# Masked attention pooling over key sequences with a two-layer scoring network

A Trainium2 kernel in raw Bass, and a series of changes to it. Each change is traced through the code, then its result is given.

The kernel handles 2048 queries as 128 tiles of 16 rows, in groups of four, and works through 136 software-pipelined steps unrolled on every engine. The sync engine loads keys into ten slots, the vector engine transposes them in four pieces, the GpSimd engine builds per-query weights in `weff`, and the tensor engine computes the hidden layer into `hP`. The scalar and vector engines form the leaky activation in a ring of three `act` buffers, and `second_layer` accumulates a group's scores in `scoreP`. After four tiles `mask_scores` and the scalar engine's exponential run the softmax, the probabilities are rearranged through `probs_dram`, and `pool_keys` with `add_parts` forms the weighted sums six steps behind. Explicit semaphore counts order every hand-over, and each engine's program is one in-order stream.

## The reference

~~~python
import numpy as np
import jax
import jax.numpy as jnp
def _softmax(x, axis=-1):
    return jax.nn.softmax(x, axis=axis)
def _gelu(x):
    return jax.nn.gelu(x, approximate=True)
def _silu(x):
    return jax.nn.silu(x)
def _sigmoid(x):
    return jax.nn.sigmoid(x)
def _layernorm(x, axis=-1, eps=1e-05):
    m = jnp.mean(x, axis=axis, keepdims=True)
    v = jnp.var(x, axis=axis, keepdims=True)
    return (x - m) / jnp.sqrt(v + eps)
def _scatter_add(tgt, idx, src, axis=0):
    return tgt.at[idx].add(src)
def _segment_sum(src, seg, n):
    return jax.ops.segment_sum(src, seg, n)
kernel_name = 'mk_rec_standalone_d1_rec_r8_ef249e'
def setup_inputs(seed: int=0):
    np.random.seed(seed)
    _w = jnp.asarray
    def _rec_inputs():
        import jax
        import jax.numpy as jnp
        _rk = jax.random.key(seed)
        r_q = -9.80646e-05 + 1.00041 * jax.random.normal(jax.random.fold_in(_rk, 1), (2048, 128), jnp.float32)
        r_k = -9.97791e-05 + 0.999858 * jax.random.normal(jax.random.fold_in(_rk, 2), (2048, 200, 128), jnp.float32)
        r_mask = jax.random.randint(jax.random.fold_in(_rk, 3), (2048, 200), 0, 2, jnp.int32)
        return (r_q, r_k, r_mask)
    r_q, r_k, r_mask = _rec_inputs()
    def _L0_rec_setup():
        import jax, jax.numpy as jnp
        import numpy as np
        B, L, D, H = (512, 200, 128, 64)
        NEG = -1000000000.0
        key = jax.random.key(seed)
        ks = jax.random.split(key, 6)
        q = jax.random.normal(ks[0], (B, D), dtype=jnp.float32)
        k = jax.random.normal(ks[1], (B, L, D), dtype=jnp.float32)
        mask = jax.random.randint(ks[2], (B, L), 0, 2, dtype=jnp.int32)
        W1 = jax.random.normal(ks[3], (4 * D, H), dtype=jnp.float32) * (1.0 / np.sqrt(4 * D))
        b1 = jnp.zeros((H,), dtype=jnp.float32)
        alpha = jnp.full((1,), 0.25, dtype=jnp.float32)
        W2 = jax.random.normal(ks[4], (H, 1), dtype=jnp.float32) * (1.0 / np.sqrt(H))
        b2 = jnp.zeros((1,), dtype=jnp.float32)
        return {'q': q, 'k': k, 'mask': mask, 'W1': W1, 'b1': b1, 'alpha': alpha, 'W2': W2, 'b2': b2}
    _L0_rec_all = _L0_rec_setup()
    _L0_rec_in = {k: v for k, v in _L0_rec_all.items() if k in ('W1', 'b1', 'alpha', 'W2', 'b2')}
    del _L0_rec_all
    return {'r_q': r_q, 'r_k': r_k, 'r_mask': r_mask, 'L0_rec_W1': _L0_rec_in['W1'], 'L0_rec_b1': _L0_rec_in['b1'], 'L0_rec_alpha': _L0_rec_in['alpha'], 'L0_rec_W2': _L0_rec_in['W2'], 'L0_rec_b2': _L0_rec_in['b2']}
def reference(r_q, r_k, r_mask, L0_rec_W1, L0_rec_b1, L0_rec_alpha, L0_rec_W2, L0_rec_b2):
    import jax
    import jax.numpy as jnp
    def _L0_rec_ref(q, k, mask, W1, b1, alpha, W2, b2):
        import jax, jax.numpy as jnp
        import numpy as np
        B, L, D, H = (512, 200, 128, 64)
        NEG = -1000000000.0
        qe = jnp.broadcast_to(q[:, None, :], k.shape)
        feat = jnp.concatenate([qe, k, qe - k, qe * k], axis=-1)
        h = feat @ W1 + b1
        h = jnp.where(h >= 0, h, alpha[0] * h)
        a = (h @ W2 + b2)[..., 0]
        a = jnp.where(mask == 0, jnp.float32(NEG), a)
        w = jax.nn.softmax(a, axis=-1)
        return jnp.einsum('bl,bld->bd', w, k)
    y = _L0_rec_ref(r_q, r_k, r_mask, L0_rec_W1, L0_rec_b1, L0_rec_alpha, L0_rec_W2, L0_rec_b2)
    return y
_drawn_inputs = setup_inputs
def setup_inputs(seed=0):
    import zlib
    import numpy as np
    out = dict(_drawn_inputs(seed))
    spreads = {'L0_rec_b1': (0.0, 0.275)}
    factors = {}
    for name, (base, spread) in spreads.items():
        noise = np.random.default_rng([zlib.crc32(name.encode()), seed]).standard_normal(out[name].shape)
        drawn = base * np.exp(spread * noise) if base else spread * noise
        out[name] = jnp.asarray(drawn.astype(out[name].dtype))
    for name, factor in factors.items():
        out[name] = (out[name] * factor).astype(out[name].dtype)
    return out
~~~

## The kernel

This version passes the check below.

~~~python
from contextlib import ExitStack
import concourse.bass as bass
from concourse import mybir
F32 = mybir.dt.float32
I32 = mybir.dt.int32
ALU = mybir.AluOpType
ACT = mybir.ActivationFunctionType
AX_X = mybir.AxisListType.X
P = 128
B, L, D, H = 2048, 200, 128, 64
SUB = 16
KP = P // SUB
J = L // KP
TILES = B // SUB
GT = 4
GROUPS = TILES // GT
SLOTS = 10
LAG = 6
AHEAD = SLOTS - LAG - 1
STEPS = TILES + LAG + 2
QUADS = 4
QP = P // QUADS
HALF_Q = QP // 2
BQ = SUB // QUADS
CD = D // QP
HALVES = 2
PAIRS = 4
TBUF = 3
ABUF = 3
CUTS = [0, 6, 12, 18, J]
PIECES = len(CUTS) - 1
HEAD_J = 12
HSETS = 3
NEG = -1000000000.0
def ge(eng, sem, value):
    if value > 0:
        eng.wait_ge(sem, value)
def attention_pooling(nc, r_q, r_k, r_mask, W1, b1, alpha, W2, b2, out):
    k_tiles = r_k.rearrange("(n b) (i j) d -> n (b i) (j d)", b=SUB, i=KP)
    mask_rows = r_mask.rearrange("(g s c w) l -> g c s w l", s=GT, c=QUADS, w=BQ)
    out_rows = out.rearrange("(g s c w) d -> g c s w d", s=GT, c=QUADS, w=BQ)
    q_rows = r_q.rearrange("(t y a w) d -> a y t (w d)", y=QP, a=QUADS, w=BQ)
    w1_rows = W1.rearrange("(f x) h -> x f h", x=QP)
    probs_dram = nc.dram_tensor("probs_scratch", [2, P, L], F32, kind="Internal").ap()
    probs_tiles = probs_dram.rearrange("x (c h s w) (i j) -> x h s c (w i) j", c=QUADS, h=2, s=GT, i=KP)[:, 0]
    with ExitStack() as ctx:
        def sb(name, shape, dt=F32):
            return ctx.enter_context(nc.sbuf_tensor(name, shape, dt))
        def ps(name, shape):
            return ctx.enter_context(nc.psum_tensor(name, shape, F32))
        def sem(name):
            return ctx.enter_context(nc.semaphore(name))
        keys = sb("keys", [P, SLOTS, J * D])
        keysT = sb("keysT", [P, TBUF, J * P])
        weff = sb("weff", [P, 2, BQ, CD, H])
        act = sb("act", [P, ABUF, QUADS, L])
        masks = sb("masks", [P, 2, L], I32)
        logits = sb("logits", [P, L])
        expd = sb("expd", [P, 2, L])
        probs_k = sb("probs_k", [P, 2, GT, J])
        pool_w = sb("pool_w", [P, 2, J, SUB])
        parts = sb("parts", [P, GT, D])
        pooled = sb("pooled", [P, 2, D])
        neg_max = sb("neg_max", [P, 1])
        exp_sum = sb("exp_sum", [P, 2])
        inv_sum = sb("inv_sum", [P, 2])
        own_b = sb("own_b", [P, SUB])
        quad_b = sb("quad_b", [P, SUB])
        place = sb("place", [P, GT, P])
        neg = sb("neg", [P, 1])
        nshift = sb("nshift", [P, GROUPS])
        qX = sb("qX", [P, TILES, BQ, CD])
        wk = sb("wk", [P, CD, H])
        al = sb("al", [P, 1])
        al1 = sb("al1", [P, 1])
        sgn2 = sb("sgn2", [P, 1])
        sgn = sb("sgn", [P, 1])
        wp = sb("wp", [P, CD, H])
        b1s = sb("b1s", [P, 1])
        b1c = sb("b1c", [P, 1])
        b2c = sb("b2c", [P, 1])
        w2c = sb("w2c", [P, 1])
        w2win = sb("w2win", [P, 2 * HALF_Q - 2])
        biast = sb("biast", [P, TILES, HALVES, QUADS])
        hP = ps("hP", [P, 6, 512])
        scoreP = ps("scoreP", [P, 512])
        poolP = ps("poolP", [P, 512])
        keys_in = [sem(f"keys_in{x}") for x in range(SLOTS)]
        mask_in = [sem(f"mask_in{x}") for x in range(2)]
        q_in = sem("q_in")
        w1_in = sem("w1_in")
        params_in = sem("params_in")
        consts_base = sem("consts_base")
        consts_done = sem("consts_done")
        zeroed = sem("zeroed")
        fold = sem("fold")
        qx_done = sem("qx_done")
        bias_mm = sem("bias_mm")
        bias_done = sem("bias_done")
        shift_mm = sem("shift_mm")
        keysT_done = sem("keysT_done")
        weffq_done = sem("weffq_done")
        weff_done = sem("weff_done")
        main_done = sem("main_done")
        t_done = sem("t_done")
        act_done = sem("act_done")
        score_done = sem("score_done")
        logits_ready = sem("logits_ready")
        scores_read = sem("scores_read")
        max_done = sem("max_done")
        exp_done = sem("exp_done")
        inv_done = sem("inv_done")
        probs_out = sem("probs_out")
        probs_in = [sem(f"probs_in{x}") for x in range(2 * GT)]
        poolw_done = sem("poolw_done")
        part_done = sem("part_done")
        parts_done = sem("parts_done")
        pooled_done = sem("pooled_done")
        pooled_moved = sem("pooled_moved")
        out_done = [sem(f"out_done{x}") for x in range(2)]
        w1 = act[:].rearrange("p k a l -> p (k a l)")[:, 0:4 * CD * H].rearrange("p (f c h) -> p f c h", f=4, c=CD)
        bias = keysT[:, 2, 0:TILES * HALVES * QUADS].rearrange("p (n k a) -> p n k a", k=HALVES, a=QUADS)
        wq = pool_w[:, 0, :, :].rearrange("p j b -> p (j b)")[:, 0:CD * H].rearrange("p (c h) -> p c h", c=CD)
        q_sb = keys[:, SLOTS - 1, 0:B // P * D]
        block = ctx.enter_context(nc.Block())
        @block.sync
        def _(sp):
            def load_keys(n):
                for x in range(PIECES):
                    at = slice(CUTS[x] * D, CUTS[x + 1] * D)
                    sp.dma_start(keys[:, n % SLOTS, at], k_tiles[n][:, at]).then_inc(keys_in[n % SLOTS], 16)
            def load_mask(g):
                for c in range(QUADS):
                    sp.dma_start(masks[QP * c:QP * c + HALF_Q, g % 2, :],
                                 mask_rows[g, c]).then_inc(mask_in[g % 2], 16)
            sp.dma_start(al[:], alpha.rearrange("(a b) -> a b", b=1).broadcast_to([P, 1])).then_inc(params_in, 16)
            sp.dma_start(b2c[:], b2.rearrange("(a b) -> a b", b=1).broadcast_to([P, 1])).then_inc(params_in, 16)
            for r in range(2):
                sp.dma_start(b1c[H * r:H * r + H, :], b1.rearrange("(a b) -> a b", b=1)).then_inc(params_in, 16)
                sp.dma_start(w2c[H * r:H * r + H, :], W2).then_inc(params_in, 16)
            for a in range(QUADS):
                sp.dma_start(q_sb[QP * a:QP * a + QP, :].rearrange("y (t e) -> y t e", e=BQ * D),
                             q_rows[a]).then_inc(q_in, 16)
            for a in range(QUADS):
                sp.dma_start(w1[QP * a:QP * a + QP].rearrange("x f c h -> x (f c) h"),
                             w1_rows).then_inc(w1_in, 16)
            load_keys(0)
            for n in range(1, SLOTS):
                if n == 3:
                    sp.wait_ge(zeroed, 1)
                    load_mask(0)
                    load_mask(1)
                if n == SLOTS - 1:
                    sp.wait_ge(qx_done, 1)
                load_keys(n)
            for n in range(STEPS):
                if SLOTS <= n + AHEAD < TILES:
                    sp.wait_ge(part_done, n + AHEAD - SLOTS + 1)
                    load_keys(n + AHEAD)
                g = n // GT - 1
                if n % GT == 1 and 0 <= g < GROUPS - 2:
                    sp.wait_ge(scores_read, g + 1)
                    load_mask(g + 2)
                g = (n - 1) // GT - 1
                if n % GT == 1 and 0 <= g < GROUPS:
                    sp.wait_ge(exp_done, g + 1)
                    ge(sp, poolw_done, (g - 1) * GT)
                    sp.dma_start(probs_dram[g % 2], expd[:, g % 2, :]).then_inc(probs_out, 16)
                    sp.wait_ge(probs_out, (g + 1) * 16)
                    for t in range(GT):
                        sp.dma_start(probs_k[:, g % 2, t, :], probs_tiles[g % 2, t]
                                     ).then_inc(probs_in[GT * (g % 2) + t], 16)
                m = n - 1 - LAG
                if m % GT == GT - 1 and 0 <= m < TILES:
                    g = m // GT
                    sp.wait_ge(pooled_moved, g + 1)
                    for c in range(QUADS):
                        sp.dma_start(out_rows[g, c], pooled[QP * c:QP * c + HALF_Q, g % 2, :]
                                     ).then_inc(out_done[g % 2], 16)
            for x in range(2):
                sp.wait_ge(out_done[x], 16 * QUADS * (GROUPS // 2))
        @block.gpsimd
        def _(pool):
            g_ = nc.gpsimd
            def weights(n):
                ge(pool, weff_done, n)
                ge(pool, main_done, PAIRS * (n - 1))
                g_.tensor_tensor(weff[:, n % 2, :, :, :], qX[:, n, :, :].unsqueeze(3).broadcast_to([P, BQ, CD, H]),
                                 wp[:].unsqueeze(1).broadcast_to([P, BQ, CD, H]), ALU.mult
                                 ).then_inc(weffq_done, 1)
                pool.wait_ge(weffq_done, n + 1)
                g_.tensor_tensor(weff[:, n % 2, :, :, :], weff[:, n % 2, :, :, :],
                                 wk[:].unsqueeze(1).broadcast_to([P, BQ, CD, H]), ALU.add
                                 ).then_inc(weff_done, 1)
            g_.memset(own_b[:], 1.0).then_inc(consts_base, 1)
            g_.memset(quad_b[:], 0.0).then_inc(consts_base, 1)
            g_.memset(place[:], 0.0).then_inc(consts_base, 1)
            pool.wait_ge(fold, 7)
            pool.wait_ge(qx_done, 1)
            weights(0)
            pool.wait_ge(consts_base, 3)
            g_.affine_select(out=own_b[:], in_=own_b[:], compare_op=ALU.is_ge, fill=0.0, base=0,
                             pattern=[[-KP, SUB]], channel_multiplier=1).then_inc(consts_base, 1)
            pool.wait_ge(consts_base, 4)
            g_.affine_select(out=own_b[:], in_=own_b[:], compare_op=ALU.is_ge, fill=0.0, base=KP - 1,
                             pattern=[[KP, SUB]], channel_multiplier=-1).then_inc(consts_base, 1)
            for c in range(QUADS):
                pool.wait_ge(consts_base, 5 + c)
                g_.affine_select(out=quad_b[:], in_=quad_b[:], compare_op=ALU.not_equal, fill=1.0,
                                 base=-QP * c, pattern=[[-1, SUB]], channel_multiplier=1
                                 ).then_inc(consts_base, 1)
            pool.wait_ge(consts_base, 5 + QUADS)
            for t in range(GT):
                g_.tensor_copy(place[:, t, :].rearrange("p (c z) -> p c z", c=QUADS)[:, :, BQ * t:BQ * t + BQ],
                               quad_b[:].rearrange("p (c w) -> p c w", c=QUADS)).then_inc(consts_done, 1)
            for n in range(STEPS):
                if n + 1 < TILES:
                    weights(n + 1)
                m = n + 1 - LAG
                if 0 <= m < TILES:
                    g, t = m // GT, m % GT
                    pool.wait_ge(probs_in[GT * (g % 2) + t], (g // 2 + 1) * 16)
                    ge(pool, part_done, m - 1)
                    g_.tensor_tensor(pool_w[:, m % 2, :, :],
                                     probs_k[:, g % 2, t, :].unsqueeze(2).broadcast_to([P, J, SUB]),
                                     own_b[:].unsqueeze(1).broadcast_to([P, J, SUB]), ALU.mult
                                     ).then_inc(poolw_done, 1)
        @block.scalar
        def _(act_e):
            a_ = nc.scalar
            def scale_pair(p):
                if not 0 <= p < PAIRS * TILES:
                    return
                n, k, pair, h = p // PAIRS, p // 2 % 2, p % 2, p // 2
                act_e.wait_ge(main_done, p + 1)
                if pair == 0:
                    ge(act_e, score_done, h - ABUF + 1)
                for a in (2 * pair, 2 * pair + 1):
                    a_.activation(act[:, h % ABUF, a, :], hP[:, 2 * (p % HSETS) + a % 2, 0:L], ACT.Identity,
                                  bias=biast[:, n, k, a:a + 1], scale=al[:]).then_inc(t_done, 1)
            def fill(g):
                a_.activation(logits[:], neg[:].broadcast_to([P, L]), ACT.Identity, bias=nshift[:, g:g + 1]).then_inc(logits_ready, 1)
            a_.preload_act_table(ACT.Exp)
            act_e.wait_ge(bias_done, QUADS + 1)
            for n in range(STEPS):
                m = n - 1 - LAG
                if 0 <= m < TILES:
                    act_e.wait_ge(part_done, m + 1)
                    ge(act_e, pooled_done, m // GT)
                    a_.activation(parts[:, m % GT, :], poolP[:, 0:D], ACT.Copy).then_inc(parts_done, 1)
                scale_pair(PAIRS * n - 1)
                g = (n - 1) // GT - 1
                if n % GT == 1 and 0 <= g < GROUPS:
                    act_e.wait_ge(max_done, g + 1)
                    ge(act_e, probs_out, (g - 1) * 16)
                    ge(act_e, inv_done, g - 1)
                    a_.activation(expd[:, g % 2, :], logits[:], ACT.Exp, bias=neg_max[:],
                                  accum_out=exp_sum[:, g % 2:g % 2 + 1]).then_inc(exp_done, 1)
                    if g + 1 < GROUPS:
                        act_e.wait_ge(exp_done, g + 1)
                        fill(g + 1)
                scale_pair(PAIRS * n)
                if n == 0:
                    act_e.wait_ge(fold, 11)
                    fill(0)
                if m % GT == GT - 1 and 0 <= m < TILES:
                    g = m // GT
                    act_e.wait_ge(pooled_done, g + 1)
                    act_e.wait_ge(inv_done, g + 1)
                    ge(act_e, out_done[g % 2], g // 2 * 16 * QUADS)
                    a_.activation(pooled[:, g % 2, :], poolP[:, D:2 * D], ACT.Copy,
                                  scale=inv_sum[:, g % 2:g % 2 + 1]).then_inc(pooled_moved, 1)
                scale_pair(PAIRS * n + 1)
                scale_pair(PAIRS * n + 2)
        @block.vector
        def _(dve):
            v_ = nc.vector
            def transpose_piece(n, piece):
                if n >= TILES:
                    return
                if piece == 0:
                    dve.wait_ge(keys_in[n % SLOTS], (n // SLOTS + 1) * 16 * PIECES)
                    ge(dve, main_done, PAIRS * (n + 1 - TBUF))
                j0, j1 = CUTS[piece:piece + 2]
                v_.transpose(keysT[:, n % TBUF, j0 * D:j1 * D], keys[:, n % SLOTS, j0 * D:j1 * D]).then_inc(keysT_done, 1)
            def activate(p):
                if not 0 <= p < PAIRS * TILES:
                    return
                h, pair = p // 2 % ABUF, p % 2
                dve.wait_ge(t_done, 2 * p + 2)
                bank = 2 * (p % HSETS)
                v_.tensor_tensor(act[:, h, 2 * pair:2 * pair + 2, :], hP[:, bank:bank + 2, 0:L],
                                 act[:, h, 2 * pair:2 * pair + 2, :], ALU.max).then_inc(act_done, 1)
            def mask_scores(g):
                dve.wait_ge(score_done, HALVES * GT * (g + 1))
                dve.wait_ge(logits_ready, g + 1)
                dve.wait_ge(mask_in[g % 2], (g // 2 + 1) * (16 * QUADS))
                v_.copy_predicated(logits[:].rearrange("p (i j) -> p i j", i=KP),
                                   masks[:, g % 2, :].rearrange("p (i j) -> p i j", i=KP),
                                   scoreP[:, 0:L].rearrange("p (j i) -> p i j", i=KP)
                                   ).then_inc(scores_read, 1)
                dve.wait_ge(scores_read, g + 1)
                ge(dve, exp_done, g)
                v_.tensor_reduce(neg_max[:], logits[:], AX_X, ALU.max, negate=True).then_inc(max_done, 1)
            v_.memset(masks[:].rearrange("p a l -> p (a l)"), 0).then_inc(zeroed, 1)
            v_.memset(scoreP[:], 0.0)
            v_.memset(poolP[:], 0.0)
            v_.memset(w2win[:], 0.0).then_inc(zeroed, 1)
            v_.memset(neg[:], NEG).then_inc(zeroed, 1)
            dve.wait_ge(q_in, 16 * QUADS)
            v_.transpose(qX[:].rearrange("p (t y) w c -> p t (w c) y", y=QP), q_sb).then_inc(qx_done, 1)
            dve.wait_ge(w1_in, 16 * QUADS)
            dve.wait_ge(params_in, 6 * 16)
            v_.tensor_scalar(sgn2[:], al[:], 1.0, 2.0, ALU.is_le, ALU.mult).then_inc(fold, 1)
            v_.tensor_tensor(wq[:], w1[:, 0, :, :], w1[:, 2, :, :], ALU.add).then_inc(fold, 1)
            v_.tensor_tensor(wk[:], w1[:, 1, :, :], w1[:, 2, :, :], ALU.subtract).then_inc(fold, 1)
            dve.wait_ge(fold, 1)
            v_.tensor_scalar(sgn[:], sgn2[:], 1.0, None, ALU.subtract).then_inc(fold, 1)
            dve.wait_ge(fold, 4)
            v_.tensor_scalar(wk[:], wk[:], sgn[:], None, ALU.mult).then_inc(fold, 1)
            v_.tensor_scalar(wp[:], w1[:, 3, :, :], sgn[:], None, ALU.mult).then_inc(fold, 1)
            v_.tensor_scalar(wq[:], wq[:], sgn[:], None, ALU.mult).then_inc(fold, 1)
            v_.tensor_scalar(b1s[:], b1c[:], sgn[:], None, ALU.mult).then_inc(fold, 1)
            v_.tensor_scalar(al1[:], al[:], 1.0, None, ALU.subtract).then_inc(fold, 1)
            dve.wait_ge(zeroed, 2)
            for r in range(2):
                mm = v_.tensor_scalar(w2win[H * r:H * r + H, HALF_Q - 2 + r:HALF_Q - 1 + r], w2c[H * r:H * r + H, :],
                                      sgn[H * r:H * r + H, :], None, ALU.mult)
            mm.then_inc(fold, 1)
            for piece in range(2):
                transpose_piece(0, piece)
            dve.wait_ge(bias_mm, 1)
            dve.wait_ge(fold, 9)
            for a in range(QUADS):
                v_.tensor_scalar(bias[:, :, :, a], hP[:, a, 0:TILES * HALVES].rearrange("p (n k) -> p n k", k=HALVES),
                                 b1s[:], None, ALU.add).then_inc(bias_done, 1)
            dve.wait_ge(bias_done, QUADS)
            v_.tensor_scalar(biast[:], bias[:], al1[:], None, ALU.mult).then_inc(bias_done, 1)
            for piece in range(2, 4):
                transpose_piece(0, piece)
            dve.wait_ge(shift_mm, 1)
            v_.tensor_scalar(nshift[:], scoreP[:, 0:GROUPS], b2c[:], -1.0, ALU.add, ALU.mult).then_inc(fold, 1)
            for piece in range(2):
                transpose_piece(1, piece)
            for n in range(STEPS):
                g = n // GT - 1
                group = n % GT == 0 and 0 <= g < GROUPS
                g_late = (n - 1) // GT - 1
                late = n % GT == 1 and 0 <= g_late < GROUPS
                transpose_piece(n + 1, 2)
                activate(PAIRS * n - 1)
                transpose_piece(n + 1, 3)
                if late:
                    dve.wait_ge(exp_done, g_late + 1)
                    ge(dve, pooled_moved, g_late - 1)
                    v_.reciprocal(inv_sum[:, g_late % 2:g_late % 2 + 1], exp_sum[:, g_late % 2:g_late % 2 + 1]
                                  ).then_inc(inv_done, 1)
                activate(PAIRS * n)
                transpose_piece(n + 2, 0)
                activate(PAIRS * n + 1)
                transpose_piece(n + 2, 1)
                activate(PAIRS * n + 2)
                if group:
                    mask_scores(g)
        @block.tensor
        def _(pe):
            t_ = nc.tensor
            def pair_block(p, c):
                n, k, pair = p // PAIRS, p // 2 % 2, p % 2
                kT = keysT[:, n % TBUF, :].rearrange("p (j c y) -> p j c y", j=J, c=CD)
                for a in (2 * pair, 2 * pair + 1):
                    for r in range(2):
                        w = 2 * k + r
                        mm = t_.matmul(hP[H * r:H * r + H, 2 * (p % HSETS) + a % 2, 0:L],
                                       weff[QP * a:QP * a + QP, n % 2, w, c, :],
                                       kT[QP * a:QP * a + QP, :, c, KP * w:KP * w + KP],
                                       start=(c == 0), stop=(c == CD - 1))
                return mm
            def first_layer(p):
                begins = p < PAIRS * TILES
                if begins:
                    if p % PAIRS == 0:
                        pe.wait_ge(keysT_done, PIECES * (p // PAIRS + 1))
                        pe.wait_ge(weff_done, p // PAIRS + 1)
                    ge(pe, act_done, p - HSETS + 1)
                for c in range(CD // 2):
                    if p > 0:
                        mm = pair_block(p - 1, c + CD // 2)
                        if c == CD // 2 - 1:
                            mm.then_inc(main_done, 1)
                    if begins:
                        pair_block(p, c)
            def second_layer(n, k):
                pe.wait_ge(act_done, PAIRS * n + 2 * k + 2)
                if n == 0 and k == 0:
                    pe.wait_ge(fold, 11)
                if n % GT == 0 and k == 0:
                    ge(pe, scores_read, n // GT)
                t = HALVES * (n % GT) + k
                for a in range(QUADS):
                    mm = t_.matmul(scoreP[QP * a:QP * a + HALF_Q, 0:L],
                                   w2win[:, HALF_Q - 2 - 2 * t:2 * HALF_Q - 2 - 2 * t],
                                   act[:, (HALVES * n + k) % ABUF, a, :], start=(t == 0), stop=(t == HALVES * GT - 1))
                mm.then_inc(score_done, 1)
            def pool_keys(m, j0, j1):
                if j0 == 0:
                    pe.wait_ge(poolw_done, m + 1)
                    ge(pe, parts_done, m)
                    ge(pe, pooled_moved, m // GT)
                for j in range(j0, j1):
                    c = j % QUADS
                    mm = t_.matmul(poolP[QP * c:QP * c + SUB, 0:D], pool_w[:, m % 2, j, :],
                                   keys[:, m % SLOTS, j * D:(j + 1) * D], start=(j < QUADS), stop=(j + QUADS >= J))
                if j1 == J:
                    mm.then_inc(part_done, 1)
            def add_parts(g):
                pe.wait_ge(consts_done, GT)
                pe.wait_ge(parts_done, GT * (g + 1))
                for t in range(GT):
                    mm = t_.matmul(poolP[:, D:2 * D], place[:, t, :], parts[:, t, :], start=(t == 0),
                                   stop=(t == GT - 1))
                mm.then_inc(pooled_done, 1)
            pe.wait_ge(fold, 7)
            pe.wait_ge(qx_done, 1)
            q_cols = qX[:].rearrange("p n (k r) c -> p r c n k", r=2)
            for c in range(CD):
                for a in range(QUADS):
                    for r in range(2):
                        mm = t_.matmul(hP[H * r:H * r + H, a, 0:TILES * HALVES], wq[QP * a:QP * a + QP, c, :],
                                       q_cols[QP * a:QP * a + QP, r, c], start=(c == 0), stop=(c == CD - 1))
            mm.then_inc(bias_mm, 1)
            pe.wait_ge(fold, 10)
            pe.wait_ge(bias_done, QUADS)
            by_group = bias[:].rearrange("p (g s) k a -> p s k a g", s=GT)
            for s in range(GT):
                for k in range(HALVES):
                    t = HALVES * s + k
                    for a in range(QUADS):
                        mm = t_.matmul(scoreP[QP * a:QP * a + HALF_Q, 0:GROUPS],
                                       w2win[:, HALF_Q - 2 - 2 * t:2 * HALF_Q - 2 - 2 * t], by_group[:, s, k, a, :],
                                       start=(t == 0), stop=(t == HALVES * GT - 1))
            mm.then_inc(shift_mm, 1)
            for n in range(STEPS):
                m = n - LAG
                late = n > LAG and m % GT == 0
                if n < TILES:
                    first_layer(PAIRS * n)
                    first_layer(PAIRS * n + 1)
                if n == TILES:
                    first_layer(PAIRS * n)
                if late and m <= TILES:
                    add_parts(m // GT - 1)
                if 0 <= m < TILES and not late:
                    pool_keys(m, 0, HEAD_J)
                if 0 <= n - 1 < TILES:
                    second_layer(n - 1, 0)
                if n < TILES:
                    first_layer(PAIRS * n + 2)
                    first_layer(PAIRS * n + 3)
                if 0 <= m < TILES:
                    pool_keys(m, 0 if late else HEAD_J, J)
                if 0 <= n - 1 < TILES:
                    second_layer(n - 1, 1)
_INS = ["r_q", "r_k", "r_mask", "L0_rec_W1", "L0_rec_b1", "L0_rec_alpha", "L0_rec_W2", "L0_rec_b2"]
def kernel(**inputs):
    import numpy as np
    import concourse.bacc as bacc
    from concourse.bass_utils import run_bass_kernel_spmd
    nc = bacc.Bacc("TRN2", target_bir_lowering=False, num_devices=1)
    arrays, args = {}, []
    for name in _INS:
        a = np.ascontiguousarray(inputs[name])
        arrays[f"in_{name}"] = a
        args.append(nc.dram_tensor(f"in_{name}", a.shape, mybir.dt.from_np(a.dtype), kind="ExternalInput").ap())
    args.append(nc.dram_tensor("out_rows", (B, D), F32, kind="ExternalOutput").ap())
    attention_pooling(nc, *args)
    r = run_bass_kernel_spmd(nc, [arrays], core_ids=[0])
    return r.results[0]["out_rows"]
~~~

## The check

Each version is built for the chip and then run in the instruction-level simulator with its race detector on. The run must end, and the outputs must be finite and agree with the reference within bounds. A version can fail by a data race (a PSUM bank conflict among them), a semaphore race, a deadlock, NaN or inf, wrong values, a read of memory that it has not written, or a refusal by the build. The simulator fills memory that was never written with NaN and refuses most reads of bytes that still belong to an earlier tile.

## Change 1, to the kernel above

~~~diff
--- before.py
+++ after.py
@@ -29,6 +29,9 @@
 ABUF = 3
 CUTS = [0, 6, 12, 18, J]
 PIECES = len(CUTS) - 1
+LOAD_CUTS = [0, 3, 6, 9, 12, 15, 18, 21, J]
+PARTS = len(LOAD_CUTS) - 1
+WINDOW = 4
 HEAD_J = 12
 HSETS = 3
 NEG = -1000000000.0
@@ -125,10 +128,15 @@
         block = ctx.enter_context(nc.Block())
         @block.sync
         def _(sp):
+            def load_part(n, x):
+                n_, x_ = (n, x - WINDOW) if x >= WINDOW else (n - 1, x - WINDOW + PARTS)
+                if n_ >= 0:
+                    sp.wait_ge(keys_in[n_ % SLOTS], (n_ // SLOTS * PARTS + x_ + 1) * 16)
+                at = slice(LOAD_CUTS[x] * D, LOAD_CUTS[x + 1] * D)
+                sp.dma_start(keys[:, n % SLOTS, at], k_tiles[n][:, at]).then_inc(keys_in[n % SLOTS], 16)
             def load_keys(n):
-                for x in range(PIECES):
-                    at = slice(CUTS[x] * D, CUTS[x + 1] * D)
-                    sp.dma_start(keys[:, n % SLOTS, at], k_tiles[n][:, at]).then_inc(keys_in[n % SLOTS], 16)
+                for x in range(PARTS):
+                    load_part(n, x)
             def load_mask(g):
                 for c in range(QUADS):
                     sp.dma_start(masks[QP * c:QP * c + HALF_Q, g % 2, :],
@@ -154,22 +162,26 @@
                     sp.wait_ge(qx_done, 1)
                 load_keys(n)
             for n in range(STEPS):
-                if SLOTS <= n + AHEAD < TILES:
-                    sp.wait_ge(part_done, n + AHEAD - SLOTS + 1)
-                    load_keys(n + AHEAD)
-                g = n // GT - 1
-                if n % GT == 1 and 0 <= g < GROUPS - 2:
-                    sp.wait_ge(scores_read, g + 1)
-                    load_mask(g + 2)
-                g = (n - 1) // GT - 1
-                if n % GT == 1 and 0 <= g < GROUPS:
-                    sp.wait_ge(exp_done, g + 1)
-                    ge(sp, poolw_done, (g - 1) * GT)
-                    sp.dma_start(probs_dram[g % 2], expd[:, g % 2, :]).then_inc(probs_out, 16)
-                    sp.wait_ge(probs_out, (g + 1) * 16)
-                    for t in range(GT):
-                        sp.dma_start(probs_k[:, g % 2, t, :], probs_tiles[g % 2, t]
-                                     ).then_inc(probs_in[GT * (g % 2) + t], 16)
+                for x in range(PARTS):
+                    if SLOTS <= n + AHEAD < TILES:
+                        if x == 0:
+                            sp.wait_ge(part_done, n + AHEAD - SLOTS + 1)
+                        load_part(n + AHEAD, x)
+                    g = (n - 1) // GT - 1
+                    if n % GT == 1 and x == 1 and 0 <= g < GROUPS:
+                        sp.wait_ge(exp_done, g + 1)
+                        ge(sp, poolw_done, (g - 1) * GT)
+                        sp.dma_start(probs_dram[g % 2], expd[:, g % 2, :]).then_inc(probs_out, 16)
+                    g = (n - 1) // GT - 1
+                    if n % GT == 1 and x == 7 and 0 <= g < GROUPS:
+                        sp.wait_ge(probs_out, (g + 1) * 16)
+                        for t in range(GT):
+                            sp.dma_start(probs_k[:, g % 2, t, :], probs_tiles[g % 2, t]
+                                         ).then_inc(probs_in[GT * (g % 2) + t], 16)
+                    g = n // GT - 1
+                    if n % GT == 2 and x == PARTS // 2 and 0 <= g < GROUPS - 2:
+                        sp.wait_ge(scores_read, g + 1)
+                        load_mask(g + 2)
                 m = n - 1 - LAG
                 if m % GT == GT - 1 and 0 <= m < TILES:
                     g = m // GT
@@ -279,7 +291,7 @@
                 if n >= TILES:
                     return
                 if piece == 0:
-                    dve.wait_ge(keys_in[n % SLOTS], (n // SLOTS + 1) * 16 * PIECES)
+                    dve.wait_ge(keys_in[n % SLOTS], (n // SLOTS + 1) * 16 * PARTS)
                     ge(dve, main_done, PAIRS * (n + 1 - TBUF))
                 j0, j1 = CUTS[piece:piece + 2]
                 v_.transpose(keysT[:, n % TBUF, j0 * D:j1 * D], keys[:, n % SLOTS, j0 * D:j1 * D]).then_inc(keysT_done, 1)
~~~

The change splits each key tile's load into eight parts, paces them with waits on earlier parts' counts in `keys_in`, and spreads the probability and mask transfers among them. Two things are to be checked: whether each intermediate `keys_in` wait in `load_part` identifies the part it names while later parts increment the same semaphore, and whether `transpose_piece` starts only after all `PARTS` of its tile have landed.

For parts 0 to 3 of tile 0, `n_` is -1, so `load_part` issues all four without a wait, and each adds 16 to `keys_in[0]`. `load_part(0, 4)` has `n_ = 0` and `x_ = 0` and waits for `keys_in[0]` at 16, which is meant to name part 0. Four transfers worth 64 counts can be in flight there. The Trainium skill's page "DMA: Bandwidth & Descriptors" states that a DMA's 16 counts are separate engine completions and that a later DMA's early ones can fill an earlier one's total. Counts of parts 1 to 3 can therefore satisfy the wait while part 0 is still writing.

`transpose_piece` waits for `(n // SLOTS + 1) * 16 * PARTS`, which is 128 for tile 0, the sum of all eight parts. Tile 10 adds to the same semaphore only after `part_done` reaches 1, so this place holds. The parts write disjoint columns, so on a chip only the pacing would loosen; the ambiguous wait at 16 is still a semaphore race.

Verdict: it fails with a semaphore race.

Result: the version failed with a semaphore race.

~~~text
SemaphoreRace: SP (I-71) waits for semaphore $100 keys_in0 >= 16, which can be met by SP (I-66) (incremented it to 16) and also by SP (I-69) (incremented it to 64): on hardware the wait may pass after either.
~~~

## Change 2, to the kernel above

~~~diff
--- before.py
+++ after.py
@@ -29,6 +29,9 @@
 ABUF = 3
 CUTS = [0, 6, 12, 18, J]
 PIECES = len(CUTS) - 1
+LOAD_CUTS = [0, 3, 6, 9, 12, 15, 18, 21, J]
+PARTS = len(LOAD_CUTS) - 1
+WINDOW = 4
 HEAD_J = 12
 HSETS = 3
 NEG = -1000000000.0
@@ -85,7 +88,7 @@
         hP = ps("hP", [P, 6, 512])
         scoreP = ps("scoreP", [P, 512])
         poolP = ps("poolP", [P, 512])
-        keys_in = [sem(f"keys_in{x}") for x in range(SLOTS)]
+        keys_in = [sem(f"keys_in{x}") for x in range(WINDOW)]
         mask_in = [sem(f"mask_in{x}") for x in range(2)]
         q_in = sem("q_in")
         w1_in = sem("w1_in")
@@ -125,10 +128,14 @@
         block = ctx.enter_context(nc.Block())
         @block.sync
         def _(sp):
+            def load_part(n, x):
+                i = n * PARTS + x
+                ge(sp, keys_in[i % WINDOW], i // WINDOW * 16)
+                at = slice(LOAD_CUTS[x] * D, LOAD_CUTS[x + 1] * D)
+                sp.dma_start(keys[:, n % SLOTS, at], k_tiles[n][:, at]).then_inc(keys_in[i % WINDOW], 16)
             def load_keys(n):
-                for x in range(PIECES):
-                    at = slice(CUTS[x] * D, CUTS[x + 1] * D)
-                    sp.dma_start(keys[:, n % SLOTS, at], k_tiles[n][:, at]).then_inc(keys_in[n % SLOTS], 16)
+                for x in range(PARTS):
+                    load_part(n, x)
             def load_mask(g):
                 for c in range(QUADS):
                     sp.dma_start(masks[QP * c:QP * c + HALF_Q, g % 2, :],
@@ -154,22 +161,26 @@
                     sp.wait_ge(qx_done, 1)
                 load_keys(n)
             for n in range(STEPS):
-                if SLOTS <= n + AHEAD < TILES:
-                    sp.wait_ge(part_done, n + AHEAD - SLOTS + 1)
-                    load_keys(n + AHEAD)
-                g = n // GT - 1
-                if n % GT == 1 and 0 <= g < GROUPS - 2:
-                    sp.wait_ge(scores_read, g + 1)
-                    load_mask(g + 2)
-                g = (n - 1) // GT - 1
-                if n % GT == 1 and 0 <= g < GROUPS:
-                    sp.wait_ge(exp_done, g + 1)
-                    ge(sp, poolw_done, (g - 1) * GT)
-                    sp.dma_start(probs_dram[g % 2], expd[:, g % 2, :]).then_inc(probs_out, 16)
-                    sp.wait_ge(probs_out, (g + 1) * 16)
-                    for t in range(GT):
-                        sp.dma_start(probs_k[:, g % 2, t, :], probs_tiles[g % 2, t]
-                                     ).then_inc(probs_in[GT * (g % 2) + t], 16)
+                for x in range(PARTS):
+                    if SLOTS <= n + AHEAD < TILES:
+                        if x == 0:
+                            sp.wait_ge(part_done, n + AHEAD - SLOTS + 1)
+                        load_part(n + AHEAD, x)
+                    g = (n - 1) // GT - 1
+                    if n % GT == 1 and x == 1 and 0 <= g < GROUPS:
+                        sp.wait_ge(exp_done, g + 1)
+                        ge(sp, poolw_done, (g - 1) * GT)
+                        sp.dma_start(probs_dram[g % 2], expd[:, g % 2, :]).then_inc(probs_out, 16)
+                    g = (n - 1) // GT - 1
+                    if n % GT == 1 and x == 7 and 0 <= g < GROUPS:
+                        sp.wait_ge(probs_out, (g + 1) * 16)
+                        for t in range(GT):
+                            sp.dma_start(probs_k[:, g % 2, t, :], probs_tiles[g % 2, t]
+                                         ).then_inc(probs_in[GT * (g % 2) + t], 16)
+                    g = n // GT - 1
+                    if n % GT == 2 and x == PARTS // 2 and 0 <= g < GROUPS - 2:
+                        sp.wait_ge(scores_read, g + 1)
+                        load_mask(g + 2)
                 m = n - 1 - LAG
                 if m % GT == GT - 1 and 0 <= m < TILES:
                     g = m // GT
@@ -278,8 +289,11 @@
             def transpose_piece(n, piece):
                 if n >= TILES:
                     return
+                for x in range(PARTS):
+                    if CUTS[piece] <= LOAD_CUTS[x] < CUTS[piece + 1]:
+                        i = n * PARTS + x
+                        dve.wait_ge(keys_in[i % WINDOW], (i // WINDOW + 1) * 16)
                 if piece == 0:
-                    dve.wait_ge(keys_in[n % SLOTS], (n // SLOTS + 1) * 16 * PIECES)
                     ge(dve, main_done, PAIRS * (n + 1 - TBUF))
                 j0, j1 = CUTS[piece:piece + 2]
                 v_.transpose(keysT[:, n % TBUF, j0 * D:j1 * D], keys[:, n % SLOTS, j0 * D:j1 * D]).then_inc(keysT_done, 1)
@@ -453,14 +467,14 @@
                 if 0 <= m < TILES and not late:
                     pool_keys(m, 0, HEAD_J)
                 if 0 <= n - 1 < TILES:
-                    second_layer(n - 1, 0)
+                    second_layer(n - 1, 1)
                 if n < TILES:
                     first_layer(PAIRS * n + 2)
                     first_layer(PAIRS * n + 3)
                 if 0 <= m < TILES:
                     pool_keys(m, 0 if late else HEAD_J, J)
-                if 0 <= n - 1 < TILES:
-                    second_layer(n - 1, 1)
+                if n < TILES:
+                    second_layer(n, 0)
 _INS = ["r_q", "r_k", "r_mask", "L0_rec_W1", "L0_rec_b1", "L0_rec_alpha", "L0_rec_W2", "L0_rec_b2"]
 def kernel(**inputs):
     import numpy as np
~~~

The change loads keys in eight parts over `WINDOW` rotating semaphores, makes `transpose_piece` wait per part, interleaves the other transfers, and issues `second_layer` earlier. Two things are to be checked: whether each `keys_in` semaphore has at most one load in flight and its thresholds cover every part read, and whether `second_layer(n, 0)` can wait on `scores_read` without blocking what `mask_scores` needs.

Part `x` of tile `n` has `i = n * PARTS + x` and uses `keys_in[i % WINDOW]`. Before issue, `ge(sp, keys_in[i % WINDOW], i // WINDOW * 16)` demands the full counts of every earlier load on that semaphore, part `i - 4` included. One load is in flight per semaphore, and `(i // WINDOW + 1) * 16` means that part `i` has landed. `CUTS` steps by 6 and `LOAD_CUTS` by 3 up to 18, so piece `q` waits for parts 2q and 2q+1, and the last two cover 18 to 25. Every column read is covered.

At n = 4(g+1), `second_layer(n, 0)` waits for `scores_read` at g+1. `mask_scores(g)` needs `score_done` at 8(g+1), completed by `second_layer(n - 1, 1)` earlier in that step. Ahead of it stands `activate(PAIRS * n + 2)`, fed by a `scale_pair` that needs `main_done` at 4n+3, from `first_layer(PAIRS * n + 3)` earlier in the step, and `score_done` at 2n-1, from `second_layer(n - 1, 0)` one step before. Nothing that raises `scores_read` stands behind the wait.

Verdict: it passes the check.

Result: the version passed the check.

## Change 3, on top of change 2

~~~diff
--- before.py
+++ after.py
@@ -172,7 +172,7 @@
                         ge(sp, poolw_done, (g - 1) * GT)
                         sp.dma_start(probs_dram[g % 2], expd[:, g % 2, :]).then_inc(probs_out, 16)
                     g = (n - 1) // GT - 1
-                    if n % GT == 1 and x == 7 and 0 <= g < GROUPS:
+                    if n % GT == 1 and x == 5 and 0 <= g < GROUPS:
                         sp.wait_ge(probs_out, (g + 1) * 16)
                         for t in range(GT):
                             sp.dma_start(probs_k[:, g % 2, t, :], probs_tiles[g % 2, t]
@@ -359,23 +359,20 @@
             for n in range(STEPS):
                 g = n // GT - 1
                 group = n % GT == 0 and 0 <= g < GROUPS
-                g_late = (n - 1) // GT - 1
-                late = n % GT == 1 and 0 <= g_late < GROUPS
                 transpose_piece(n + 1, 2)
                 activate(PAIRS * n - 1)
                 transpose_piece(n + 1, 3)
-                if late:
-                    dve.wait_ge(exp_done, g_late + 1)
-                    ge(dve, pooled_moved, g_late - 1)
-                    v_.reciprocal(inv_sum[:, g_late % 2:g_late % 2 + 1], exp_sum[:, g_late % 2:g_late % 2 + 1]
-                                  ).then_inc(inv_done, 1)
                 activate(PAIRS * n)
+                if group:
+                    mask_scores(g)
                 transpose_piece(n + 2, 0)
                 activate(PAIRS * n + 1)
+                if group:
+                    dve.wait_ge(exp_done, g + 1)
+                    ge(dve, pooled_moved, g - 1)
+                    v_.reciprocal(inv_sum[:, g % 2:g % 2 + 1], exp_sum[:, g % 2:g % 2 + 1]).then_inc(inv_done, 1)
                 transpose_piece(n + 2, 1)
                 activate(PAIRS * n + 2)
-                if group:
-                    mask_scores(g)
         @block.tensor
         def _(pe):
             t_ = nc.tensor
@@ -467,14 +464,14 @@
                 if 0 <= m < TILES and not late:
                     pool_keys(m, 0, HEAD_J)
                 if 0 <= n - 1 < TILES:
-                    second_layer(n - 1, 1)
+                    second_layer(n - 1, 0)
                 if n < TILES:
                     first_layer(PAIRS * n + 2)
                     first_layer(PAIRS * n + 3)
                 if 0 <= m < TILES:
                     pool_keys(m, 0 if late else HEAD_J, J)
-                if n < TILES:
-                    second_layer(n, 0)
+                if 0 <= n - 1 < TILES:
+                    second_layer(n - 1, 1)
 _INS = ["r_q", "r_k", "r_mask", "L0_rec_W1", "L0_rec_b1", "L0_rec_alpha", "L0_rec_W2", "L0_rec_b2"]
 def kernel(**inputs):
     import numpy as np
~~~

The change moves `mask_scores` and the reciprocal into the middle of the group's step, restores the earlier `second_layer` order, and issues the `probs_k` loads two parts sooner. Two things are to be checked: whether the vector engine's waits on `score_done` and `exp_done` can be met without the `activate` calls behind them, and whether `probs_k` is loaded only after `probs_out` confirms the `probs_dram` write.

At n = 4(g+1), `mask_scores(g)` stands after `activate(PAIRS * n)`. Its `score_done` count of 8(g+1) ends with `second_layer(n - 1, 1)`, issued behind `first_layer(PAIRS * n + 3)`, which needs `act_done` at 4n+1; `activate(PAIRS * n)` gives that. The `exp_done` wait stands after `activate(PAIRS * n + 1)`. The exponential is in scalar step n+1, behind the pair 4n+3, which needs `main_done` at 4n+4 from `first_layer(PAIRS * (n + 1))`. That call needs `act_done` at 4n+2, already supplied, and all four transposes of tile n+1, whose pieces 2 and 3 open this vector step. `activate(PAIRS * n + 2)` is in neither chain, so both waits are met.

The `probs_dram` write is issued at `x == 1`, after `exp_done` at g+1 and `poolw_done` at 4(g-1), so group g-2 has left that half of `probs_k`. At `x == 5` the sync engine waits for `probs_out` at 16(g+1), the full count of this single outstanding write, before the four loads. The loads read landed data.

Verdict: it passes the check.

Result: the version passed the check.

## Change 4, on top of change 2

~~~diff
--- before.py
+++ after.py
@@ -88,7 +88,7 @@
         hP = ps("hP", [P, 6, 512])
         scoreP = ps("scoreP", [P, 512])
         poolP = ps("poolP", [P, 512])
-        keys_in = [sem(f"keys_in{x}") for x in range(WINDOW)]
+        keys_in = [sem(f"keys_in{x}") for x in range(SLOTS)]
         mask_in = [sem(f"mask_in{x}") for x in range(2)]
         q_in = sem("q_in")
         w1_in = sem("w1_in")
@@ -467,14 +467,14 @@
                 if 0 <= m < TILES and not late:
                     pool_keys(m, 0, HEAD_J)
                 if 0 <= n - 1 < TILES:
-                    second_layer(n - 1, 1)
+                    second_layer(n - 1, 0)
                 if n < TILES:
                     first_layer(PAIRS * n + 2)
                     first_layer(PAIRS * n + 3)
                 if 0 <= m < TILES:
                     pool_keys(m, 0 if late else HEAD_J, J)
-                if n < TILES:
-                    second_layer(n, 0)
+                if 0 <= n - 1 < TILES:
+                    second_layer(n - 1, 1)
 _INS = ["r_q", "r_k", "r_mask", "L0_rec_W1", "L0_rec_b1", "L0_rec_alpha", "L0_rec_W2", "L0_rec_b2"]
 def kernel(**inputs):
     import numpy as np
~~~

The change allocates `SLOTS` semaphores for `keys_in` while indexing stays modulo `WINDOW`, and returns both `second_layer` calls to tile `n - 1`. Two things are to be checked: whether `load_part` and `transpose_piece` agree on the semaphore and count for every part, and whether the restored `second_layer` order meets the `score_done` and `scores_read` waits around `mask_scores` and `act` reuse.

Both `load_part` and `transpose_piece` compute `i = n * PARTS + x` and index `keys_in[i % WINDOW]`, so only entries 0 to 3 of the ten semaphores are touched and six stay at zero unwaited. A part is issued after the count `i // WINDOW * 16`, and its reader waits for `(i // WINDOW + 1) * 16`. With one load in flight per semaphore, that count means that part `i` has landed. The two sides agree.

The halves finish in the order 2n-2, 2n-1 during step n. `scale_pair(PAIRS * n)` reuses an `act` buffer after `score_done` at 2n-2, met in step n-1. `scale_pair(PAIRS * n + 2)` needs 2n-1, given by `second_layer(n - 1, 0)`, which precedes `first_layer(PAIRS * n + 2)`. At n = 4(g+1), `mask_scores(g)` waits for 8(g+1) = 2n, reached by `second_layer(n - 1, 1)` at the end of step n. The `scores_read` wait for tile 4(g+1) comes only in tensor step n+1, after all tensor work that `mask_scores(g)` uses has been issued, so `scoreP` restarts after it was read.

Verdict: it passes the check.

Result: the version passed the check.

## Change 5, on top of change 4

~~~diff
--- before.py
+++ after.py
@@ -88,7 +88,7 @@
         hP = ps("hP", [P, 6, 512])
         scoreP = ps("scoreP", [P, 512])
         poolP = ps("poolP", [P, 512])
-        keys_in = [sem(f"keys_in{x}") for x in range(SLOTS)]
+        keys_in = [sem(f"keys_in{x}") for x in range(WINDOW)]
         mask_in = [sem(f"mask_in{x}") for x in range(2)]
         q_in = sem("q_in")
         w1_in = sem("w1_in")
@@ -172,7 +172,7 @@
                         ge(sp, poolw_done, (g - 1) * GT)
                         sp.dma_start(probs_dram[g % 2], expd[:, g % 2, :]).then_inc(probs_out, 16)
                     g = (n - 1) // GT - 1
-                    if n % GT == 1 and x == 7 and 0 <= g < GROUPS:
+                    if n % GT == 1 and x == 5 and 0 <= g < GROUPS:
                         sp.wait_ge(probs_out, (g + 1) * 16)
                         for t in range(GT):
                             sp.dma_start(probs_k[:, g % 2, t, :], probs_tiles[g % 2, t]
~~~

The change allocates `WINDOW` semaphores for `keys_in` instead of `SLOTS`, and moves the `probs_out` wait and the `probs_k` loads from part 7 to part 5 of the step. Two things are to be checked: whether every index into `keys_in` stays within `WINDOW`, and whether the earlier `probs_out` wait still orders the `probs_dram` write before its reads without blocking key loads that its completion depends on.

`load_part` and `transpose_piece` are the only users of `keys_in`, and both index it with `i % WINDOW`. `WINDOW` is 4, so the indices are 0 to 3 and the four-entry list is enough. The thresholds do not depend on the list's length: issue waits for `i // WINDOW * 16` and the reader for 16 more, with one load in flight per semaphore.

At n = 4(g+1)+1 the write of `expd` into `probs_dram` is issued at `x == 1`, after `exp_done` at g+1 and `poolw_done` at 4(g-1). Once issued, it needs no other engine. Parts 2 to 5 of tile n+3, where the loop loads that tile, come next and wait only for loads four parts earlier. The wait for `probs_out` at 16(g+1) then stands before the four `probs_k` loads, and since each group waits out its own write, that total is reached only when this one has landed. Parts 6 and 7 stay behind the wait, but they feed `transpose_piece(n + 3, 3)` in vector step n+2, on which the write does not depend. The order holds without a circle.

Verdict: it passes the check.

Result: the version passed the check.

## Change 6, on top of change 4

~~~diff
--- before.py
+++ after.py
@@ -70,9 +70,10 @@
         own_b = sb("own_b", [P, SUB])
         quad_b = sb("quad_b", [P, SUB])
         place = sb("place", [P, GT, P])
-        neg = sb("neg", [P, 1])
+        neg = sb("neg", [P, L])
         nshift = sb("nshift", [P, GROUPS])
         qX = sb("qX", [P, TILES, BQ, CD])
+        wq = sb("wq", [P, CD, H])
         wk = sb("wk", [P, CD, H])
         al = sb("al", [P, 1])
         al1 = sb("al1", [P, 1])
@@ -172,7 +173,7 @@
                         ge(sp, poolw_done, (g - 1) * GT)
                         sp.dma_start(probs_dram[g % 2], expd[:, g % 2, :]).then_inc(probs_out, 16)
                     g = (n - 1) // GT - 1
-                    if n % GT == 1 and x == 7 and 0 <= g < GROUPS:
+                    if n % GT == 1 and x == 5 and 0 <= g < GROUPS:
                         sp.wait_ge(probs_out, (g + 1) * 16)
                         for t in range(GT):
                             sp.dma_start(probs_k[:, g % 2, t, :], probs_tiles[g % 2, t]
~~~

The change widens `neg` to `L` columns, allocates a buffer `wq` although the later alias into `pool_w` stays, and issues the `probs_k` loads at part 5. Two things are to be checked: whether all SBUF tensors, with the larger `neg` and the added `wq`, fit in the usable bytes per partition, and whether the `probs_k` loads still follow both `probs_out` and the last readers of their half.

Every `sb` tensor is entered into one `ExitStack`, so none is freed before the kernel ends. Per partition `keys` takes 10·25·128·4 = 128,000 bytes, `keysT` 38,400, `act` 9,600, and `weff` and `qX` 8,192 each. In the version it starts from, everything allocated before `biast` sums to 207,984 bytes. Widening `neg` from 4 to 800 bytes adds 796, and the new `wq` adds 4·64·4 = 1,024, even though the name is later rebound to the alias in `pool_w` and the buffer is never used. The sum becomes 209,804.

The Trainium skill's page "SBUF — State Buffer" gives 224 KiB per partition less 16 KiB of descriptor scratch, that is 212,992 bytes. At most 3,188 remain, while `biast`, the last SBUF tensor, needs 128·2·4·4 = 4,096. Its allocation cannot be placed.

The loads at `x == 5` still follow `probs_out` at 16(g+1), and the write before them follows `poolw_done` at 4(g-1). That place is sound, but no program gets built.

Verdict: the build refuses it.

Result: the version was refused by the build.

~~~text
AssertionError: ran out of SBUF while allocating tensor biast (dt.float32[128, 128, 2, 4]); need 4096B, have 2728B (base=226616, top=229344)
  line 491, in kernel: attention_pooling(nc, *args)
  line 88, in attention_pooling: biast = sb("biast", [P, TILES, HALVES, QUADS])
  line 51, in sb: return ctx.enter_context(nc.sbuf_tensor(name, shape, dt))
~~~
